# A change to a kernel

A Trainium2 kernel in Tile for eight cores. Each change is traced through the code before it is run; then its result is given, and at the end why.

## The inputs

From the reference program:

~~~python
kernel_name = 'mk_xattn_ffn_d1_seqx_r4_7411a9'
~~~

The reference program's inputs, by name, type and shape, before any split over the cores:

~~~text
x: bfloat16 [2, 512, 256]
ctx_1024: bfloat16 [2, 1024, 256]
L0_xattn_cos: bfloat16 [1024, 32]
L0_xattn_sin: bfloat16 [1024, 32]
L0_xattn_ln_lat_g: bfloat16 [256]
L0_xattn_ln_lat_b: bfloat16 [256]
L0_xattn_ln_ctx_g: bfloat16 [256]
L0_xattn_ln_ctx_b: bfloat16 [256]
L0_xattn_Wq: bfloat16 [256, 1024]
L0_xattn_Wkv: bfloat16 [256, 2048]
L0_xattn_Wo: bfloat16 [1024, 256]
L0_xattn_bo: bfloat16 [256]
L0_ffn_wg: bfloat16 [256, 8]
L0_ffn_W: bfloat16 [8, 256, 256]
L0_ffn_b: bfloat16 [8, 256]
~~~

## The kernel

This version passes the check below. Lines that stand in the diff are not repeated here, as marked.

~~~python
import numpy as np
import concourse.bass as bass
from concourse import mybir
from concourse.masks import make_identity
BF = mybir.dt.bfloat16
F32 = mybir.dt.float32
# ... lines 7 to 18 stand in the diff
E_HI = float(np.exp(np.float64(11.0 + SHIFT)))
E_LO = float(np.exp(np.float64(-11.0 + SHIFT)))
SCALE = 0.125
# ... lines 22 to 390 stand in the diff
                wo_mm(1)
                t.matmul(x1[:, 0:D], ones_row[:], bo_sb[:], start=False, stop=True)
                wu = big("wu2")
                warm(wu[:, 512:1024], 6)
                st2 = cp.tile([128, 6], F32, name="st2")
                mv2 = cp.tile([128, 2], F32, name="mv2")
                ln2 = cp.tile([128, 1], F32, name="ln2")
                rs2 = cp.tile([128, 1], F32, name="rs2")
                h_sb = cp.tile([128, D], BF, name="h_sb")
                x1s = cp.tile([128, D], F32, name="x1s")
                hT = cp.tile([128, 2, 128], BF, name="hT")
                v.bn_stats(st2[:], x1[:, 0:D])
                v.bn_aggr(mv2[:], st2[:])
                s.activation(ln2[:], mv2[:, 1:2], AF.Ln, bias=eps_c[:, 0:1])
                s.activation(rs2[:], ln2[:], AF.Exp, scale=-0.5)
                v.tensor_scalar(h_sb[:], x1[:, 0:D], mv2[:, 0:1], rs2[:], op0=OP.subtract, op1=OP.mult)
                s.copy(x1s[:], x1[:, 0:D])
                tp = one("htp", BF)
                for k in range(2):
                    t.transpose(tp[:, k * 128:(k + 1) * 128], h_sb[:, k * 128:(k + 1) * 128], ident[:])
                v.tensor_copy(hT[:].rearrange("p k n -> p (k n)"), tp[:, 0:256])
                lg = wu
                for k in range(2):
                    t.matmul(lg[:, 0:NE], hT[:, k], wg_sb[:, k], start=k == 0, stop=k == 1)
                ysb = cp.tile([128, NE * D], BF, name="ysb")
                for c in range(4):
                    for k in range(2):
                        t.matmul(ys[c // 2][:, (c % 2) * 512:(c % 2 + 1) * 512], hT[:, k], weT[:, k, c * 512:(c + 1) * 512], start=False, stop=k == 1)
                m8 = cp.tile([128, 8], F32, name="m8")
                i8 = cp.tile([128, 8], U32, name="i8")
                nm = cp.tile([128, 1], F32, name="nm")
                esum = cp.tile([128, 1], F32, name="esum")
                ej = cp.tile([128, NE], F32, name="ej")
                gate = cp.tile([128, 1], F32, name="gate")
                ohf = cp.tile([128, NE], F32, name="ohf")
                ohg = cp.tile([128, NE], F32, name="ohg")
                dg = cp.tile([128, NE, 128], BF, name="dg")
# ... lines 428 to 435 stand in the diff
                for e in range(NE):
                    v.tensor_scalar(dg[:, e], ident[:], ohf[:, e:e + 1], None, op0=OP.mult)
                for c in range(4):
                    sl = slice(c * 512, (c + 1) * 512)
                    if c == 2:
                        v.tensor_copy(ysb[:, sl], ys[c // 2][:, (c % 2) * 512:(c % 2 + 1) * 512])
                    else:
                        s.copy(ysb[:, sl], ys[c // 2][:, (c % 2) * 512:(c % 2 + 1) * 512])
                v.reciprocal(gate[:], esum[:])
                v.tensor_scalar(ohg[:], ohf[:], gate[:], None, op0=OP.mult)
                yo = one("yo")
                for e in range(NE):
                    t.matmul(yo[:, 0:D], dg[:, e], ysb[:, e * D:(e + 1) * D], start=e == 0, stop=e == NE - 1)
                loc = one("loc")
                t.matmul(loc[:, 0:NE], Lm[:], ohb[:], start=True, stop=False)
                for c in range(8):
                    t.matmul(loc[:, 0:NE], pm[:, c], oh_all[:, c], start=False, stop=c == 7)
                kj = cp.tile([128, NE], F32, name="kj")
# ... lines 454 to 463 stand in the diff
~~~

## The check

Each version is built for the chip and then run in the instruction-level simulator with its race detector on. The run must end, and the outputs must be finite and agree with the reference within bounds. A version can fail by a data race, a semaphore race, a deadlock, NaN or inf, wrong values, a read of memory that it has not written, or a refusal by the build. The simulator fills memory that was never written with NaN and refuses most reads of bytes that still belong to an earlier tile. Tile gives a tile its slot at its first write; tiles of one tag take their slots in the order in which the code first writes them, while other ready work may be reordered; a deadlock over slots is found when the kernel is built.

## Change 1, to the kernel above

~~~diff
--- before.py
+++ after.py
@@ -7,12 +7,8 @@
 U32 = mybir.dt.uint32
 AF = mybir.ActivationFunctionType
 OP = mybir.AluOpType
-AX = mybir.AxisListType
 ET = mybir.EngineType
 HD = 64
-HPC = 4
-N = 512
-S = 1024
 D = 256
 EPS = 1e-5
 SHIFT = -50.0
@@ -22,369 +18,331 @@
 NE = 8
 CAP = 128.0
 GROUPS = [list(range(8))]
+ALL = ("core_a", "core_b", "hbm")
 def input_shard_spec():
     return {
-        "ctx_1024": ("core_a", None, None),
-        "L0_xattn_Wq": (None, ("core_b", "hbm")),
+        "x": ("core_a", ("core_b", "hbm"), None),
+        "ctx_1024": ("core_a", ("core_b", "hbm"), None),
+        "L0_xattn_Wq": (None, ALL),
     }
 def kernel(tc, ins, outs):
     nc = tc.nc
     v, s, g, t, sy = nc.vector, nc.scalar, nc.gpsimd, nc.tensor, nc.sync
     out = outs[0]
-    x = ins["x"]
-    ctx = ins["ctx_1024"]
     Wkv = ins["L0_xattn_Wkv"]
     with tc.sbuf_pool(name="c", bufs=1) as cp, tc.sbuf_pool(name="w", bufs=2) as wp, \
             tc.psum_pool(name="ps", bufs=1) as pp:
         def big(name):
             return pp.tile([128, 1024], F32, name=name, tag="big", bufs=3)
+        def bigb(name):
+            return pp.tile([128, 2048], BF, name=name, tag="big", bufs=3)
         def one(name, dt=F32):
             return pp.tile([128, 512 if dt == F32 else 1024], dt, name=name, tag="one", bufs=2)
-        ctx_sb = cp.tile([128, 8, D], BF, name="ctx_sb")
-        x_sb = cp.tile([128, 4, D], BF, name="x_sb")
-        wk_sb = cp.tile([128, 2, 256], BF, name="wk_sb")
-        wv_sb = cp.tile([128, 2, 256], BF, name="wv_sb")
-        wq_sb = cp.tile([128, 2, 256], BF, name="wq_sb")
-        cs_sb = cp.tile([128, 2, 8, 32], BF, name="cs_sb")
+        x_sb = cp.tile([128, D], BF, name="x_sb")
+        ctx_sb = cp.tile([128, 2, D], BF, name="ctx_sb")
+        wk_sb = cp.tile([128, 2, 128], BF, name="wk_sb")
+        wv_sb = cp.tile([128, 2, 128], BF, name="wv_sb")
+        wq_sb = cp.tile([128, 2, 128], BF, name="wq_sb")
+        cs_sb = cp.tile([128, 2, 4, 2, 32], BF, name="cs_sb")
         gbr = cp.tile([8, 128], BF, name="gbr")
-        xo_sb = cp.tile([128, D], BF, name="xo_sb")
         wo_sb = cp.tile([128, 8, D], BF, name="wo_sb")
+        we_sb = [cp.tile([128, 4, 2, D], BF, name=f"we_sb{i}") for i in range(2)]
         weT = cp.tile([128, 2, NE * D], BF, name="weT")
         wg_sb = cp.tile([128, 2, NE], BF, name="wg_sb")
         bo_sb = cp.tile([1, D], BF, name="bo_sb")
         be_sb = cp.tile([1, NE * D], BF, name="be_sb")
         pid = sy.partition_id()
-        ctx_v = ctx[0, :, :].rearrange("(p t) d -> p t d", t=8)
-        s.dma_start(out=ctx_sb[:, 0:4], in_=ctx_v[:, 0:4])
+        s.dma_start(out=x_sb[:], in_=ins["x"][0, :, :])
+        s.dma_start(out=ctx_sb[:], in_=ins["ctx_1024"][0, :, :].rearrange("(p t) d -> p t d", t=2))
         s.preload_act_table_set("natural_log_exp_and_others")
-        s.dma_start(out=cs_sb[:, 0], in_=ins["L0_xattn_cos"][:, :].rearrange("(p t) c -> p t c", t=8))
-        s.dma_start(out=cs_sb[:, 1], in_=ins["L0_xattn_sin"][:, :].rearrange("(p t) c -> p t c", t=8))
-        s.dma_start(out=wq_sb[:], in_=ins["L0_xattn_Wq"][:, :].rearrange("(k p) c -> p k c", p=128))
-        s.dma_start(out=ctx_sb[:, 4:8], in_=ctx_v[:, 4:8])
-        xb = x[bass.ds(pid // 4, 1), :, :]
-        sy.dma_start(out=x_sb[:], in_=xb.rearrange("b (j p) d -> p (b j) d", p=128))
+        for a, nm in enumerate(("L0_xattn_cos", "L0_xattn_sin")):
+            s.dma_start(out=cs_sb[:, a], in_=ins[nm][:, :].rearrange("(g p t) c -> p g t c", g=4, t=2))
         wkv_v = Wkv[:, :].rearrange("(k p) c -> p k c", p=128)
-        off = (pid % 4) * 256
-        sy.dma_start(out=wk_sb[:], in_=wkv_v[:, :, bass.ds(off, 256)])
-        sy.dma_start(out=wv_sb[:], in_=wkv_v[:, :, bass.ds(off + 1024, 256)])
+        sy.dma_start(out=wk_sb[:], in_=wkv_v[:, :, bass.ds(pid * 128, 128)])
+        sy.dma_start(out=wq_sb[:], in_=ins["L0_xattn_Wq"][:, :].rearrange("(k p) c -> p k c", p=128))
+        sy.dma_start(out=wv_sb[:], in_=wkv_v[:, :, bass.ds(pid * 128 + 1024, 128)])
+        we_v = ins["L0_ffn_W"][:, :, :].rearrange("e (q p) h -> p e q h", p=128)
+        sy.dma_start(out=we_sb[0][:], in_=we_v[:, 0:4])
         for i, nm in enumerate(("L0_xattn_ln_lat_g", "L0_xattn_ln_lat_b", "L0_xattn_ln_ctx_g", "L0_xattn_ln_ctx_b")):
             g.dma_start(out=gbr[2 * i:2 * i + 2, :], in_=ins[nm][:].rearrange("(k p) -> k p", p=128))
-        for b in range(2):
-            sy.dma_start(out=xo_sb[b * 64:(b + 1) * 64, :], in_=x[b, bass.ds(pid * 64, 64), :])
-        sy.dma_start(out=wo_sb[:], in_=ins["L0_xattn_Wo"][:, :].rearrange("(k p) d -> p k d", p=128))
         sy.dma_start(out=wg_sb[:], in_=ins["L0_ffn_wg"][:, :].rearrange("(k p) e -> p k e", p=128))
         sy.dma_start(out=bo_sb[:], in_=ins["L0_xattn_bo"][:].rearrange("(o d) -> o d", o=1))
         sy.dma_start(out=be_sb[:], in_=ins["L0_ffn_b"][:, :].rearrange("(o e) d -> o (e d)", o=1))
-        we_v = ins["L0_ffn_W"][:, :, :].rearrange("e f h -> (e f) h")
-        for k in range(2):
-            sy.dma_start_transpose(out=weT[:, k], in_=we_v[:, k * 128:(k + 1) * 128])
+        def late_loads():
+            sy.dma_start(out=wo_sb[:], in_=ins["L0_xattn_Wo"][:, :].rearrange("(k p) d -> p k d", p=128))
+            sy.dma_start(out=we_sb[1][:], in_=we_v[:, 4:8])
         ident = cp.tile([128, 128], BF, name="ident")
-        make_identity(nc, ident[:])
         ones_row = cp.tile([1, 128], BF, name="ones_row")
-        v.memset(ones_row[:], 1.0)
         eps_c = cp.tile([128, 2], F32, name="eps_c")
-        v.memset(eps_c[:, 0:1], EPS)
-        v.memset(eps_c[:, 1:2], EPS * EPS)
-        va = cp.tile([128, 8, HPC, HD + 1], BF, name="va")
-        v.memset(va[:, :, :, HD:HD + 1], 1.0)
-        wsw = cp.tile([128, 2, HPC, HD], BF, name="wsw")
-        wk4 = wk_sb[:].rearrange("p k (h c) -> p k h c", h=HPC)
-        csx = cp.tile([128, 8, 2, 4, 32], BF, name="csx")
-        def cs_build(eng, a, half):
-            sl = slice(half * 4, half * 4 + 4)
-            src = cs_sb[:, a, sl].unsqueeze(2).to_broadcast([128, 4, 4, 32])
-            if eng is s:
-                s.copy(csx[:, sl, a], src)
-            else:
-                eng.tensor_copy(csx[:, sl, a], src)
-        cs_build(g, 0, 1)
-        cs_build(g, 1, 1)
-        g.tensor_copy(wsw[:, :, :, 32:64], wk4[:, :, :, 0:32])
-        g.tensor_scalar(wsw[:, :, :, 0:32], wk4[:, :, :, 32:64], -1.0, None, op0=OP.mult)
+        va = [cp.tile([128, 8, 2, HD + 1], BF, name=f"va{b}") for b in range(2)]
+        zw = cp.tile([128, 512], BF, name="zw")
+        wsw = cp.tile([128, 2, 2, HD], BF, name="wsw")
+        csx = cp.tile([128, 2, 2, 4, 4, 32], BF, name="csx")
+        cT = [cp.tile([128, 2, 512], BF, name=f"cT{i}") for i in range(2)]
         iota_e = cp.tile([128, NE], F32, name="iota_e")
         Lm = cp.tile([128, 128], BF, name="Lm")
         pmt = cp.tile([128, 16, 128], BF, name="pmt")
         pm = cp.tile([128, 8, 128], BF, name="pm")
-        g.iota(iota_e[:], pattern=[[1, NE]], base=0, channel_multiplier=0, allow_small_or_imprecise_dtypes=True)
-        g.memset(Lm[:], 0.0)
-        g.memset(Lm[0:64, 0:64], 1.0)
-        g.memset(Lm[64:128, 64:128], 1.0)
-        g.affine_select(out=Lm[:], in_=Lm[:], compare_op=OP.is_ge, fill=0.0, base=-1,
-                        pattern=[[1, 128]], channel_multiplier=-1)
-        g.memset(pmt[:], 0.0)
-        g.memset(pmt[0:64, :, 64:128], 1.0)
-        g.memset(pmt[0:64, 0:8, 0:64], 1.0)
-        g.memset(pmt[64:128, 0:8, 64:128], 1.0)
-        pid_g = g.partition_id()
-        g.tensor_copy(pm[:], pmt[:, bass.ds(8 - pid_g, 8), :])
-        st = cp.tile([128, 12, 6], F32, name="st")
-        mv = cp.tile([128, 12, 2], F32, name="mv")
-        lnv = cp.tile([128, 12], F32, name="lnv")
-        rs = cp.tile([128, 12], F32, name="rs")
-        ctxn = cp.tile([128, 8, D], BF, name="ctxn")
-        xn = cp.tile([128, 4, D], BF, name="xn")
-        ctxT = cp.tile([128, 2, S], BF, name="ctxT")
-        xT = cp.tile([128, 2, N], BF, name="xT")
-        cT = cp.tile([128, 2, S], BF, name="cT")
+        st = cp.tile([128, 3, 6], F32, name="st")
+        mv = cp.tile([128, 3, 2], F32, name="mv")
+        lnv = cp.tile([128, 3], F32, name="lnv")
+        rs = cp.tile([128, 3], F32, name="rs")
+        xn = cp.tile([128, 1, D], BF, name="xn")
+        ctxn = cp.tile([128, 2, D], BF, name="ctxn")
+        xTl = cp.tile([128, 2, 128], BF, name="xTl")
+        cTl = [cp.tile([128, 2, 128], BF, name=f"cTl{i}") for i in range(2)]
+        xall = cp.tile([128, 8, 2, 128], BF, name="xall")
+        call = [cp.tile([128, 8, 2, 128], BF, name=f"call{i}") for i in range(2)]
         gbf = cp.tile([128, 8], F32, name="gbf")
-        qT = cp.tile([128, 2, N], BF, name="qT")
-        kT = cp.tile([128, 2, S], BF, name="kT")
-        on = cp.tile([128, 4, HPC, HD], BF, name="on")
-        ot = [cp.tile([128, N], BF, name=f"ot{p}") for p in range(2)]
-        rcv = [cp.tile([128, 8, 64], BF, name=f"rcv{p}") for p in range(2)]
-        zw = cp.tile([128, 512], BF, name="zw")
-        v.memset(zw[:], 0.0)
+        qT = [cp.tile([128, 2, 256], BF, name=f"qT{n}") for n in range(2)]
+        kT = [[cp.tile([128, 512], BF, name=f"kT{b}{i}") for i in range(2)] for b in range(2)]
+        on = [[cp.tile([128, 2, 2, HD], BF, name=f"on{b}{n}") for n in range(2)] for b in range(2)]
+        ot = [cp.tile([128, 8, 64], BF, name=f"ot{n}") for n in range(2)]
+        rcv = [cp.tile([128, 8, 64], BF, name=f"rcv{n}") for n in range(2)]
+        oh_all = cp.tile([128, 8, NE], BF, name="oh_all")
+        ohb = cp.tile([128, NE], BF, name="ohb")
+        fin = cp.tile([128, D], BF, name="fin")
+        fin_all = [cp.tile([64, 8, D], BF, name=f"fin_all{b}") for b in range(2)]
         def warm(ps, n):
             for _ in range(n):
                 t.matmul(ps, zw[:, 0:128], zw[:], start=True, stop=True)
-        def stats(lo, hi):
-            for i in range(lo, hi + 1):
-                if i < hi:
-                    v.bn_stats(st[:, i], ctx_sb[:, i] if i < 8 else x_sb[:, i - 8])
-                if i > lo:
-                    v.bn_aggr(mv[:, i - 1], st[:, i - 1])
         def rstd(lo, hi, scale, col):
             s.activation(lnv[:, lo:hi], mv[:, lo:hi, 1], AF.Ln, scale=scale, bias=eps_c[:, col:col + 1])
             s.activation(rs[:, lo:hi], lnv[:, lo:hi], AF.Exp, scale=-0.5)
-        def norm(i):
-            src = ctx_sb[:, i] if i < 8 else x_sb[:, i - 8]
-            dst = ctxn[:, i] if i < 8 else xn[:, i - 8]
+        def norm(dst, src, i):
             v.tensor_scalar(dst, src, mv[:, i, 0:1], rs[:, i:i + 1], op0=OP.subtract, op1=OP.mult)
-        def transp(src, lo, hi, name):
-            tp = one(name, BF)
-            for i in range(lo, hi):
-                for k in range(2):
-                    c = k * 512 + (i - lo) * 128
-                    t.transpose(tp[:, c:c + 128], src[:, i, k * 128:(k + 1) * 128], ident[:])
-            return tp
-        def aff(eng, dst, src, gi, k):
+        def aff(dst, src, gi, k):
+            v.tensor_scalar(dst, src, gbf[:, gi + k:gi + k + 1], gbf[:, gi + 2 + k:gi + 3 + k], op0=OP.mult, op1=OP.add)
+        def cs_build(eng, a, i):
+            src = cs_sb[:, a, :, i].unsqueeze(2).to_broadcast([128, 4, 4, 32])
             if eng is s:
-                s.activation(dst, src, AF.Identity, scale=gbf[:, gi + k:gi + k + 1], bias=gbf[:, gi + 2 + k:gi + 3 + k])
+                s.copy(csx[:, i, a], src)
             else:
-                v.tensor_scalar(dst, src, gbf[:, gi + k:gi + k + 1], gbf[:, gi + 2 + k:gi + 3 + k], op0=OP.mult, op1=OP.add)
-        def cs_transp(half):
+                eng.tensor_copy(csx[:, i, a], src)
+        def cs_transp(i):
             cps = one("cps", BF)
             for a in range(2):
-                for i in range(4):
-                    c = a * 512 + i * 128
-                    t.transpose(cps[:, c:c + 128], csx[:, half * 4 + i, a].rearrange("p r c -> p (r c)"), ident[:])
+                for j in range(4):
+                    c = a * 512 + j * 128
+                    t.transpose(cps[:, c:c + 128], csx[:, i, a, j].rearrange("p r c -> p (r c)"), ident[:])
             return cps
-        def cs_evac(eng, half, cps):
-            dst, src = cT[:, :, half * 512:(half + 1) * 512], cps[:].rearrange("p (a n) -> p a n", a=2)
+        def transp(tp, c0, src):
+            for k in range(2):
+                t.transpose(tp[:, c0 + k * 128:c0 + (k + 1) * 128], src[:, k * 128:(k + 1) * 128], ident[:])
+        def we_transp(q, tp):
+            for k in range(2):
+                for e in range(2):
+                    for fq in range(2):
+                        c = k * 512 + e * 256 + fq * 128
+                        ee = 2 * q + e
+                        t.transpose(tp[:, c:c + 128], we_sb[ee // 4][:, ee % 4, fq, k * 128:(k + 1) * 128], ident[:])
+        def we_evac(eng, q, tp):
+            dst, src = weT[:, :, q * 512:(q + 1) * 512], tp[:, 0:1024].rearrange("p (k n) -> p k n", k=2)
             if eng is s:
                 s.copy(dst, src)
             else:
                 v.tensor_copy(dst, src)
-        def mm_k(p, c0, c1, kk):
-            n = c1 - c0
-            o = c0 % 512
+        def mm_k(b, i, kk):
             for w in range(2):
                 for k in range(2):
-                    lhs = wk_sb[:, k, p * 128:(p + 1) * 128] if w == 0 else wsw[:, k, 2 * p:2 * p + 2].rearrange("p h c -> p (h c)")
-                    t.matmul(kk[:, w * 512 + o:w * 512 + o + n], lhs, ctxT[:, k, c0:c1], start=k == 0, stop=k == 1)
-        def ev_k(p, c0, c1, kk, eng=None):
-            n = c1 - c0
-            o = c0 % 512
+                    lhs = wk_sb[:, k] if w == 0 else wsw[:, k].rearrange("p h c -> p (h c)")
+                    t.matmul(kk[:, w * 512:(w + 1) * 512], lhs, call[i][:, b * 4:(b + 1) * 4, k], start=k == 0, stop=k == 1)
+        def ev_k(b, i, kk, eng, parts=1):
+            n = 512 // parts
             t1 = wp.tile([128, 2, 512], BF, name="kt1", bufs=2)
-            for w in range(2):
-                v.tensor_tensor(t1[:, w, 0:n], kk[:, w * 512 + o:w * 512 + o + n], cT[:, w, c0:c1], op=OP.mult)
-            (eng or v).tensor_tensor(kT[:, p, c0:c1], t1[:, 0, 0:n], t1[:, 1, 0:n], op=OP.add)
-        def mm_q(p, n0, n1, ps):
-            for k in range(2):
-                t.matmul(ps, wq_sb[:, k, p * 128:(p + 1) * 128], xT[:, k, n0:n1], start=k == 0, stop=k == 1)
-        def mm_v(t0, ps):
-            for i in range(4):
-                for k in range(2):
-                    t.matmul(ps[:, i * 256:(i + 1) * 256], ctxT[:, k, (t0 + i) * 128:(t0 + i + 1) * 128], wv_sb[:, k], start=k == 0, stop=k == 1)
-        def ev_v(t0, ps):
-            v.tensor_copy(va[:, t0:t0 + 4, :, 0:HD], ps[:].rearrange("p (i h c) -> p i h c", i=4, h=HPC))
+            for q in range(parts):
+                sl = slice(q * n, (q + 1) * n)
+                for w in range(2):
+                    v.tensor_tensor(t1[:, w, sl], kk[:, w * 512 + q * n:w * 512 + (q + 1) * n], cT[i][:, w, sl], op=OP.mult)
+                eng.tensor_tensor(kT[b][i][:, sl], t1[:, 0, sl], t1[:, 1, sl], op=OP.add)
+        def mm_q(n, qq):
+            for b in range(2):
+                for k in range(2):
+                    t.matmul(qq[:, b * 256:(b + 1) * 256], wq_sb[:, k], xall[:, b * 4:(b + 1) * 4, k, n * 64:(n + 1) * 64], start=k == 0, stop=k == 1)
+        def ev_q(eng, n, qq):
+            dst = qT[n][:].rearrange("p b n -> p (b n)")
+            if eng is s:
+                s.copy(dst, qq[:, 0:512])
+            else:
+                v.tensor_copy(dst, qq[:, 0:512])
+        def mm_v(b, i, vv):
+            for gg in range(4):
+                for k in range(2):
+                    t.matmul(vv[:, gg * 128:(gg + 1) * 128], call[i][:, b * 4 + gg, k], wv_sb[:, k], start=k == 0, stop=k == 1)
+        def ev_v(eng, b, i, vv):
+            dst = va[b][:, i * 4:(i + 1) * 4, :, 0:HD]
+            src = vv[:, 0:512].rearrange("p (g h c) -> p g h c", g=4, h=2)
+            if eng is s:
+                s.copy(dst, src)
+            else:
+                v.tensor_copy(dst, src)
         P = {}
         O = {}
-        def qk(p, sp, nh):
+        cnt = {}
+        def qk(b, n, i, gp):
             ps = big("sps")
-            for i in range(2):
-                tt = sp * 2 + i
+            for u in range(2):
+                gg = gp * 2 + u
                 for h in range(2):
-                    c = h * 512 + i * 256
-                    t.matmul(ps[:, c:c + 256], kT[h * 64:(h + 1) * 64, p, tt * 128:(tt + 1) * 128],
-                             qT[h * 64:(h + 1) * 64, p, nh * 256:(nh + 1) * 256], start=True, stop=True)
-            p_sb = wp.tile([128, 2, 2, 256], BF, name="p_sb", bufs=10)
+                    c = h * 512 + u * 256
+                    t.matmul(ps[:, c:c + 256], kT[b][i][h * 64:(h + 1) * 64, gg * 128:(gg + 1) * 128],
+                             qT[n][h * 64:(h + 1) * 64, b], start=True, stop=True)
+            p_sb = wp.tile([128, 2, 2, 256], BF, name="p_sb", bufs=8)
             s.activation(p_sb[:].rearrange("p h i n -> p (h i n)"), ps[:], AF.Exp, scale=SCALE, bias=SHIFT)
-            P[p, sp, nh] = p_sb
-        def cl(p, sp, nh):
-            v.tensor_scalar(P[p, sp, nh][:], P[p, sp, nh][:], E_HI, E_LO, op0=OP.min, op1=OP.max)
-        cnt = {}
-        def av(p, sp, nh):
+            P[b, n, i, gp] = p_sb
+        def cl(key):
+            v.tensor_scalar(P[key][:], P[key][:], E_HI, E_LO, op0=OP.min, op1=OP.max)
+        def av(b, n, i, gp):
+            if (b, n) not in O:
+                O[b, n] = pp.tile([128, 4, HD + 1], F32, name="ops", tag="one", bufs=2)
+                cnt[b, n] = 0
             for h in range(2):
-                hh = 2 * p + h
-                if hh not in O:
-                    O[hh] = pp.tile([128, 4, HD + 1], F32, name="ops", tag="one", bufs=2)
+                for u in range(2):
+                    for jj in range(2):
+                        cnt[b, n] += 1
+                        t.matmul(O[b, n][:, jj * 2 + h], P[b, n, i, gp][:, h, u, jj * 128:(jj + 1) * 128], va[b][:, i * 4 + gp * 2 + u, h],
+                                 start=cnt[b, n] == 1, stop=cnt[b, n] == 32, skip_group_check=True)
+        def fin_o(b, n):
+            rz = wp.tile([128, 4, 1], F32, name="rz", bufs=2)
+            v.reciprocal(rz[:], O[b, n][:, :, HD:HD + 1])
+            v.tensor_tensor(on[b][n][:].rearrange("p j h d -> p (j h) d"), O[b, n][:, :, 0:HD], rz[:].to_broadcast([128, 4, HD]), op=OP.mult)
+        def otr(b, n, tp):
+            for jj in range(2):
+                t.transpose(tp[:, b * 1024 + jj * 128:b * 1024 + (jj + 1) * 128], on[b][n][:, jj].rearrange("p h d -> p (h d)"), ident[:])
+            v.tensor_copy(ot[n][:, b * 4:(b + 1) * 4].rearrange("p s f -> p (s f)"), tp[:, b * 1024:b * 1024 + 256])
+        with tc.manual_schedule(engines={ET.PE, ET.Activation, ET.DVE, ET.Pool}):
+            make_identity(nc, ident[:])
+            v.memset(zw[:], 0.0)
+            v.memset(ones_row[:], 1.0)
+            v.memset(eps_c[:, 0:1], EPS)
+            v.memset(eps_c[:, 1:2], EPS * EPS)
+            for b in range(2):
+                v.memset(va[b][:, :, :, HD:HD + 1], 1.0)
+            shared = [xall[:], call[0][:], call[1][:], rcv[0][:], rcv[1][:], oh_all[:], fin_all[0][:], fin_all[1][:]]
+            with tc.collective(replica_groups=GROUPS, shared_outs=shared, sems=8) as cc:
+                def bcast(i, dst, src):
+                    cc.remote_dma_broadcast_einops(dst[:], src, remote_sem=cc.sems[i], repeat="R p k n -> S p R k n")
+                    cc.wait_inc(cc.sems[i], 16, acquire=[dst[:]])
+                def a2a(n):
+                    cc.remote_dma_broadcast_einops(rcv[n][:], ot[n][:], remote_sem=cc.sems[3 + n], rearrange="R p S f -> S p R f")
+                    cc.wait_inc(cc.sems[3 + n], 16, acquire=[rcv[n][:]])
+                wu = big("wu")
+                warm(wu[:, 0:512], 8)
+                gps = one("gps", BF)
+                t.transpose(gps[:, 0:8], gbr[:], ident[0:8, 0:8])
+                cs_build(g, 0, 1)
+                cs_build(g, 1, 1)
+                v.bn_stats(st[:, 0], x_sb[:])
+                v.bn_stats(st[:, 1], ctx_sb[:, 0])
+                v.bn_aggr(mv[:, 0], st[:, 0])
+                rstd(0, 1, 1.0 + EPS, 1)
+                cs_build(s, 0, 0)
+                v.bn_stats(st[:, 2], ctx_sb[:, 1])
+                v.bn_aggr(mv[:, 1], st[:, 1])
+                v.bn_aggr(mv[:, 2], st[:, 2])
+                rstd(1, 3, 1.0, 0)
+                cs_build(s, 1, 0)
+                norm(xn[:, 0], x_sb[:], 0)
+                tpx = one("tpx", BF)
+                transp(tpx, 0, xn[:, 0])
+                v.tensor_copy(gbf[:], gps[:, 0:8])
+                norm(ctxn[:, 0], ctx_sb[:, 0], 1)
+                for k in range(2):
+                    aff(xTl[:, k], tpx[:, k * 128:(k + 1) * 128], 0, k)
+                bcast(0, xall, xTl[:])
+                norm(ctxn[:, 1], ctx_sb[:, 1], 2)
                 for i in range(2):
-                    for j in range(2):
-                        cnt[hh] = cnt.get(hh, 0) + 1
-                        t.matmul(O[hh][:, nh * 2 + j], P[p, sp, nh][:, h, i, j * 128:(j + 1) * 128], va[:, sp * 2 + i, hh],
-                                 start=cnt[hh] == 1, stop=cnt[hh] == 32, skip_group_check=True)
-        def fin_o(hh, j0, j1):
-            nj = j1 - j0
-            rz = wp.tile([128, 4, 1], F32, name="rz", bufs=4)
-            v.reciprocal(rz[:, 0:nj], O[hh][:, j0:j1, HD:HD + 1])
-            v.tensor_tensor(on[:, j0:j1, hh], O[hh][:, j0:j1, 0:HD], rz[:, 0:nj].to_broadcast([128, nj, HD]), op=OP.mult)
-        def otr(p, j0, j1, tp):
-            for j in range(j0, j1):
-                t.transpose(tp[:, j * 128:(j + 1) * 128], on[:, j, 2 * p:2 * p + 2].rearrange("p h d -> p (h d)"), ident[:])
-            v.tensor_copy(ot[p][:, j0 * 128:j1 * 128], tp[:, j0 * 128:j1 * 128])
-        def bigb(name):
-            return pp.tile([128, 2048], BF, name=name, tag="big", bufs=3)
-        def send(p, cc):
-            cc.remote_dma_broadcast_einops(rcv[p][:], ot[p][:].rearrange("p (s f) -> p s f", s=8), remote_sem=cc.sems[p],
-                                           rearrange="R p S f -> S p R f")
-            cc.wait_inc(cc.sems[p], 16, acquire=[rcv[p][:]])
-        oh_all = cp.tile([128, 8, NE], BF, name="oh_all")
-        ohb = cp.tile([128, NE], BF, name="ohb")
-        fin = cp.tile([128, D], BF, name="fin")
-        fin_all = [cp.tile([64, 8, D], BF, name=f"fin_all{b}") for b in range(2)]
-        ENG = {ET.PE, ET.Activation, ET.DVE, ET.Pool}
-        with tc.manual_schedule(engines={ET.PE, ET.Activation, ET.DVE}):
-            wu = big("wu")
-            warm(wu[:, 0:512], 10)
-            cs_build(s, 0, 0)
-            cs_build(s, 1, 0)
-            gps = one("gps", BF)
-            t.transpose(gps[:, 0:8], gbr[:], ident[0:8, 0:8])
-            cps0 = cs_transp(0)
-            stats(0, 4)
-            rstd(0, 4, 1.0, 0)
-            stats(8, 10)
-            rstd(8, 10, 1.0 + EPS, 1)
-            cs_evac(s, 0, cps0)
-            for i in range(4):
-                norm(i)
-            v.tensor_copy(gbf[:], gps[:, 0:8])
-            tpc = transp(ctxn, 0, 4, "tpc0")
-            norm(8)
-            norm(9)
-            tpx = transp(xn, 0, 2, "tpx0")
-            aff(s, ctxT[:, 0, 0:512], tpc[:, 0:512], 4, 0)
-            aff(v, ctxT[:, 1, 0:512], tpc[:, 512:1024], 4, 1)
-            aff(s, xT[:, 0, 0:256], tpx[:, 0:256], 0, 0)
-            aff(v, xT[:, 1, 0:256], tpx[:, 512:768], 0, 1)
-            kk = big("kk0")
-            qq = big("qq0")
-            mm_k(0, 0, 256, kk)
-            mm_q(0, 0, 256, qq[:, 0:256])
-            mm_k(0, 256, 512, kk)
-            ev_k(0, 0, 256, kk)
-            s.copy(qT[:, 0, 0:256], qq[:, 0:256])
-            qk(0, 0, 0)
-            stats(10, 12)
-            rstd(10, 12, 1.0 + EPS, 1)
-            ev_k(0, 256, 512, kk)
-            qk(0, 1, 0)
-            norm(10)
-            norm(11)
-            tpx = transp(xn, 2, 4, "tpx1")
-            aff(v, xT[:, 0, 256:512], tpx[:, 0:256], 0, 0)
-            aff(v, xT[:, 1, 256:512], tpx[:, 512:768], 0, 1)
-            mm_q(0, 256, 512, qq[:, 512:768])
-            cl(0, 0, 0)
-            v.tensor_copy(qT[:, 0, 256:512], qq[:, 512:768])
-            qk(0, 0, 1)
-            stats(4, 8)
-            rstd(4, 8, 1.0, 0)
-            cl(0, 1, 0)
-            qk(0, 1, 1)
-            for i in range(4, 8):
-                norm(i)
-            cps1 = cs_transp(1)
-            tpc = transp(ctxn, 4, 8, "tpc1")
-            cs_evac(v, 1, cps1)
-            for k in range(2):
-                aff(v, ctxT[:, k, 512:1024], tpc[:, k * 512:(k + 1) * 512], 4, k)
-            cl(0, 0, 1)
-            kk = big("kk1")
-            mm_k(0, 512, 768, kk)
-            mm_k(0, 768, 1024, kk)
-            ev_k(0, 512, 1024, kk)
-            qk(0, 2, 0)
-            cl(0, 1, 1)
-            vv = big("vv0")
-            mm_v(0, vv)
-            qk(0, 3, 0)
-            ev_v(0, vv)
-            av(0, 0, 0)
-            av(0, 1, 0)
-            cl(0, 2, 0)
-            vv = big("vv1")
-            mm_v(4, vv)
-            qk(0, 2, 1)
-            av(0, 0, 1)
-            av(0, 1, 1)
-            ev_v(4, vv)
-            cl(0, 3, 0)
-            kk = big("kk2")
-            mm_k(1, 0, 512, kk)
-            qk(0, 3, 1)
-            av(0, 2, 0)
-            ev_k(1, 0, 512, kk, g)
-            qq = big("qq1")
-            mm_q(1, 0, 512, qq[:, 0:512])
-            av(0, 3, 0)
-            v.tensor_copy(qT[:, 1], qq[:, 0:512])
-            cl(0, 2, 1)
-            qk(1, 0, 0)
-            fin_o(0, 0, 2)
-            fin_o(1, 0, 2)
-            av(0, 2, 1)
-            kk = big("kk3")
-            mm_k(1, 512, 1024, kk)
-            cl(0, 3, 1)
-            qk(1, 1, 0)
-            av(0, 3, 1)
-            ev_k(1, 512, 1024, kk, g)
-        with tc.collective(replica_groups=GROUPS, shared_outs=[rcv[0][:], rcv[1][:], oh_all[:], fin_all[0][:], fin_all[1][:]], sems=5) as cc:
-            with tc.manual_schedule(engines={ET.PE, ET.Activation, ET.DVE}):
-                fin_o(0, 2, 4)
-                fin_o(1, 2, 4)
-                qk(1, 2, 0)
-                cl(1, 0, 0)
-                tp = bigb("otp0")
-                otr(0, 0, 4, tp)
-                send(0, cc)
-                qk(1, 3, 0)
-                av(1, 0, 0)
-                cl(1, 1, 0)
-                qk(1, 0, 1)
-                av(1, 1, 0)
-                cl(1, 2, 0)
-                qk(1, 1, 1)
-                av(1, 2, 0)
-                cl(1, 3, 0)
-                qk(1, 2, 1)
-                av(1, 3, 0)
-                cl(1, 0, 1)
-                fin_o(2, 0, 2)
-                qk(1, 3, 1)
-                av(1, 0, 1)
-                fin_o(3, 0, 2)
-                cl(1, 1, 1)
-                av(1, 1, 1)
-                tp = bigb("otp1")
-                otr(1, 0, 2, tp)
-                cl(1, 2, 1)
-                av(1, 2, 1)
-                cl(1, 3, 1)
-                av(1, 3, 1)
-                fin_o(2, 2, 4)
-                fin_o(3, 2, 4)
-                otr(1, 2, 4, tp)
-                send(1, cc)
+                    tpc = one("tpc", BF)
+                    transp(tpc, 0, ctxn[:, i])
+                    for k in range(2):
+                        aff(cTl[i][:, k], tpc[:, k * 128:(k + 1) * 128], 4, k)
+                g.tensor_copy(wsw[:, :, :, 32:64], wk_sb[:].rearrange("p k (h c) -> p k h c", h=2)[:, :, :, 0:32])
+                g.tensor_scalar(wsw[:, :, :, 0:32], wk_sb[:].rearrange("p k (h c) -> p k h c", h=2)[:, :, :, 32:64], -1.0, None, op0=OP.mult)
+                for i in range(2):
+                    bcast(1 + i, call[i], cTl[i][:])
+                for i in range(2):
+                    cps = cs_transp(i)
+                    s.copy(cT[i][:], cps[:].rearrange("p (a n) -> p a n", a=2))
+                for q in range(2):
+                    tp = bigb("wtp")
+                    we_transp(q, tp)
+                    we_evac(v, q, tp)
+                g.iota(iota_e[:], pattern=[[1, NE]], base=0, channel_multiplier=0, allow_small_or_imprecise_dtypes=True)
+                g.memset(Lm[:], 1.0)
+                g.affine_select(out=Lm[:], in_=Lm[:], compare_op=OP.is_ge, fill=0.0, base=-1,
+                                pattern=[[1, 128]], channel_multiplier=-1)
+                g.memset(pmt[:, 0:8], 1.0)
+                g.memset(pmt[:, 8:16], 0.0)
+                wu = big("wu1")
+                warm(wu[:, 0:512], 8)
+                qq = big("qq0")
+                mm_q(0, qq)
+                ev_q(s, 0, qq)
+                kk = big("kk00")
+                mm_k(0, 0, kk)
+                ev_k(0, 0, kk, v, parts=2)
+                v.memset(wo_sb[0:1, 0, 0:1], 0.0)
+                v.memset(we_sb[1][0:1, 0, 0, 0:1], 0.0)
+                late_loads()
+                order = [(0, 0, 0, 0), (0, 0, 0, 1), (1, 0, 0, 0), (1, 0, 0, 1), (0, 0, 1, 0), (0, 0, 1, 1), (1, 0, 1, 0), (1, 0, 1, 1)]
+                order += [(b, 1, i, gp) for b in range(2) for i in range(2) for gp in range(2)]
+                L = len(order)
+                def f_k(b, i, eng, parts=1):
+                    kk = big("kk")
+                    mm_k(b, i, kk)
+                    ev_k(b, i, kk, eng, parts)
+                def f_v(b, i, eng):
+                    vv = big("vv")
+                    mm_v(b, i, vv)
+                    ev_v(eng, b, i, vv)
+                def f_q():
+                    qq = big("qq1")
+                    mm_q(1, qq)
+                    ev_q(v, 1, qq)
+                def f_send0():
+                    a2a(0)
+                def f_otr(b, n):
+                    if (n,) not in O:
+                        O[(n,)] = bigb("otp")
+                    otr(b, n, O[(n,)])
+                fills = {0: [lambda: f_k(1, 0, v)], 1: [lambda: f_v(0, 0, v)], 2: [lambda: f_k(0, 1, v)],
+                         3: [lambda: f_v(1, 0, v)], 4: [lambda: f_k(1, 1, g)],
+                         5: [lambda: f_v(0, 1, v)], 6: [f_q], 7: [lambda: f_v(1, 1, v)],
+                         9: [lambda: fin_o(0, 0), lambda: fin_o(1, 0)],
+                         10: [lambda: f_otr(0, 0), lambda: f_otr(1, 0), f_send0]}
+                avq = []
+                qk(*order[0])
+                qk(*order[1])
+                avd = 2
+                for m in range(L):
+                    for f in fills.get(m, []):
+                        f()
+                    if m + 2 < L:
+                        qk(*order[m + 2])
+                    cl(order[m])
+                    if m == 9:
+                        g.tensor_copy(pm[:], pmt[:, bass.ds(8 - g.partition_id(), 8), :])
+                    lag = avd if m < 12 else 1
+                    avq.append(order[m])
+                    while len(avq) >= lag and (len(avq) > 1 or m == L - 1 or lag == 1):
+                        av(*avq.pop(0))
+                while avq:
+                    av(*avq.pop(0))
+                tp1 = bigb("otp1")
+                for b in range(2):
+                    fin_o(b, 1)
+                    otr(b, 1, tp1)
+                a2a(1)
                 x1 = one("x1")
-                t.matmul(x1[:, 0:D], ident[:], xo_sb[:], start=True, stop=False)
-                def wo_mm(p):
-                    for gg in range(4):
-                        for b in range(2):
-                            t.matmul(x1[b * 64:(b + 1) * 64, 0:D], rcv[p][:, b * 4 + gg], wo_sb[:, 2 * gg + p], start=False, stop=False, skip_group_check=True)
+                t.matmul(x1[:, 0:D], ident[:], x_sb[:], start=True, stop=False)
+                def wo_mm(n):
+                    for r in range(8):
+                        t.matmul(x1[n * 64:(n + 1) * 64, 0:D], rcv[n][:, r], wo_sb[:, r], start=False, stop=False, skip_group_check=True)
                 wo_mm(0)
+                for q in range(2, 4):
+                    tp = bigb("wtp")
+                    we_transp(q, tp)
+                    we_evac(s if q == 2 else v, q, tp)
                 ys = [big("y0"), big("y1")]
                 for c in range(4):
                     t.matmul(ys[c // 2][:, (c % 2) * 512:(c % 2 + 1) * 512], ones_row[:], be_sb[:, c * 512:(c + 1) * 512], start=True, stop=False)
@@ -428,8 +386,8 @@
                 v.max(m8[:], lg[:, 0:NE])
                 v.max_index(i8[:], m8[:], lg[:, 0:NE])
                 v.tensor_scalar(ohb[:], iota_e[:], i8[:, 0:1], None, op0=OP.is_equal)
-                cc.remote_dma_broadcast_einops(oh_all[:], ohb[:], remote_sem=cc.sems[2], repeat="R p e -> S p R e")
-                cc.wait_inc(cc.sems[2], 16, acquire=[oh_all[:]])
+                cc.remote_dma_broadcast_einops(oh_all[:], ohb[:], remote_sem=cc.sems[5], repeat="R p e -> S p R e")
+                cc.wait_inc(cc.sems[5], 16, acquire=[oh_all[:]])
                 v.tensor_scalar(ohf[:], iota_e[:], i8[:, 0:1], None, op0=OP.is_equal)
                 v.tensor_scalar(nm[:], m8[:, 0:1], -1.0, None, op0=OP.mult)
                 s.activation(ej[:], lg[:, 0:NE], AF.Exp, bias=nm[:], accum_out=esum[:])
@@ -454,10 +412,11 @@
                 kg = cp.tile([128, 1], F32, name="kg")
                 v.scalar_tensor_tensor(kj[:], loc[:, 0:NE], CAP, ohg[:], op0=OP.is_lt, op1=OP.mult, accum_out=kg[:])
                 v.scalar_tensor_tensor(fin[:], yo[:, 0:D], kg[:], x1s[:], op0=OP.mult, op1=OP.add)
-            for b in range(2):
-                cc.remote_dma_broadcast_einops(fin_all[b][:], fin[b * 64:(b + 1) * 64, :], remote_sem=cc.sems[3 + b], repeat="R p f -> S p R f")
-            for b in range(2):
-                cc.wait_inc(cc.sems[3 + b], 16, acquire=[fin_all[b][:]])
+                for b in range(2):
+                    cc.remote_dma_broadcast_einops(fin_all[b][:], fin[b * 64:(b + 1) * 64, :], remote_sem=cc.sems[6 + b], repeat="R p f -> S p R f")
+                for b in range(2):
+                    cc.wait_inc(cc.sems[6 + b], 16, acquire=[fin_all[b][:]])
+        out_v = out[:, :, :].rearrange("b (j u i) f -> u i (b j) f", u=2, i=64)
         for b in range(2):
             eng = sy if b == 0 else s
-            eng.dma_start(out=out[b, :, :].rearrange("(c i) f -> i c f", i=64), in_=fin_all[b][:])
+            eng.dma_start(out=out_v[b], in_=fin_all[b][:])
~~~

### Trace

1. The hunks, in order.
   - Constants `AX`, `HPC`, `N`, `S` go; `ALL` comes; `x`, `ctx_1024` and `Wq` get new shard specs.
   - Loads: `x_sb` is [128,256], `ctx_sb` [128,2,256], weights have 128 columns, `cs_sb` is regrouped, `we_sb` replaces the transposing DMA, and `late_loads` is new.
   - Setup moves into one `tc.manual_schedule` that now includes Pool, with `tc.collective(..., sems=8)` nested in it.
   - New broadcasts: `xall` and `call[0..1]` on sems 0-2. The all-to-all `rcv[n]` is on sems 3-4.
   - Attention is rewritten over (b, n, i, gp), on tags `big` (3) and `one` (2), and `p_sb` bufs drop from 10 to 8.
   - `wo_mm` is split by token half, `oh_all` moves to sem 5, `fin` to sems 6-7, and the output view changes.

2. Shards. The old code took batch `pid // 4` and columns `(pid % 4) * 256`, so pid = 4·core_a + the rest. Now `x` gives 512/4 = 128 tokens, `ctx` 1024/4 = 256, and `Wq` 1024/8 = 128 columns. `bass.ds(pid * 128, 128)` and `pid * 128 + 1024` pick the matching two heads; the last core reads 1920..2047, inside 2048.

3. Do key order and rope order agree? `ctx_sb` uses "(p t)", so token = 256g + 2p + i. The cosine view "(g p t) c" has the same order. `csx[:, i, a, j]` has 4·32 = 128 columns, transposed to `cT[i][:, a, j*128+p]`, and `kT` columns come from `call[i][:, b*4:(b+1)*4, k]`, that is (g, p). `va[b][:, i*4+gg]` uses the same g. The orders agree.

4. Norm chain. `mv` slot 0 is x with scale 1+EPS and column 1, slots 1-2 are ctx with column 0, as in the old split. `gbf` is written before the first `aff`. `gbf` columns 0-3 serve x and 4-7 ctx. `zw`, `ones_row`, `eps_c`, `ident` are all written ahead of use in the block. Removed `xo_sb` is replaced by `x_sb`, which holds exactly this core's 128 tokens.

5. Tag `one`, two slots: gps s0, tpx s1, tpc s0, tpc s1, cps s0, cps s1. The first tpc needs `v.tensor_copy(gbf[:], gps[:, 0:8])`, written above it; the second needs the x `aff` pair, also above. Then O[0,0] and O[1,0]. At m the loop pops order[m-1]: m=1 pops order[0], m=8 pops order[7], m=9 pops order[8], the first write of O[0,1]. Fill 9 runs `fin_o(0, 0)` and `fin_o(1, 0)` earlier in the same trip, after their 32nd matmul at m=8. At m=12 the lag becomes 1: order[11] and order[12] go, and O[1,1] finds the second slot free. `x1` and `htp` follow both `fin_o(b, 1)`.

6. Tag `big`, three slots. Is one needed before its release appears in code order? wu, wtp, wtp, wu1, qq0, kk00 each end before three more start. In the loop every `sps` is read by its Exp directly after, each kk/vv/qq by its evacuation. `otp` at m=10 lives over two adjacent `otr` calls. At the end y0, y1 and wu2 hold exactly three, after both late wtp tiles were evacuated. No tile waits on a later release. `p_sb`: order[m+2] reuses the slot of order[m-6], popped at m-5.

7. Producers before readers in the loop. m=0: qk order[2] = (1,0,0,0) needs kT[1][0], fill 0. m=2: order[4] needs kT[0][1], fill 2. m=4: order[6] needs kT[1][1], fill 4. m=6: order[8] needs qT[1], fill 6. av: order[0] at m=1 after `f_v(0,0)`; order[2] at m=3 after `f_v(1,0)`; order[4] at m=5; order[6] at m=7. Each fill runs first in its trip.

8. PSUM bits. O[b,n] is 4·65·4 = 1040 bytes, one bank, and four regions share it. Start is only on count 1, and 4 visits × 8 matmuls = 32 gives stop. The Trainium skill's PSUM page says first_mm clears the bank's bits, and later matmuls overwrite where a bit is clear, so the other three regions begin clean. `mm_v` restarts per gg in one bank, but earlier groups are already complete and no longer add. `mm_k` keeps w in separate banks. The two heads of `qk` use different row tiles but banks h=0 and h=1. x1 starts over 128 rows, then `wo_mm` adds on rows n·64.

9. Token routing. `qT[n]` holds (core, 64) for batch b; `ot[n][:, b*4:(b+1)*4]` has slot S = 4b + core, so `rcv[n][:, R]` holds R's heads for half n of this core, matching `wo_sb[:, r]` rows 128r. x1 rows n·64 are half n. Output "b (j u i) f -> u i (b j) f" puts rank 4b+j, half u, at its token, and (b j) merges since 512 = 4·128.

10. Expert weights. tp column k·512 + e·256 + fq·128 holds transposed [f, h chunk k], at most 1024 bf16, one bank. weT columns q·512 equal expert·256 + f. Could the one-element memsets of `wo_sb` and `we_sb[1]` spoil data? `late_loads()` is traced after them and overwrites those bytes, so the write order is tracked. The q=2,3 transposes read after that load.

11. Capacity masks. `Lm` keeps n − p − 1 ≥ 0, strict order. `pmt[8-pid+c]` is 1 exactly for c < pid; indices run from 1 to 15. Tokens are now batch-major by pid, so the old 64-row blocks are no longer needed.

12. Semaphores and Pool. Eight sems, each with one broadcast round and one `wait_inc(…, 16)`, the same count that sem 2 had; none is shared. The receive buffers are listed in `shared` and have no earlier local use. If waits block Pool in order, all cores run the same order: bcast 0, then wsw, then bcast 1 and 2, whose sources come from PE and DVE, not from anything later on Pool. `ev_k(..., g)` reads only SBUF `t1` and writes `kT`; no PSUM operand reaches Pool.

13. Legality left over: `mm_k` and `mm_q` pass [128,4,128] and [128,4,64] moving operands against flat outputs of 512 and 256 columns. The Trainium skill's limit of 512 moving columns is met; on matching free shapes it does not say. SBUF falls in size for most tiles, with `p_sb` at 16 KiB, so space is ample.

14. Weighing: no fault was followed to a failure. The riskiest new access is `mm_q`/`mm_k` reading the remotely filled `xall` and `call`, closed by `cc.wait_inc(cc.sems[i], 16, acquire=[dst[:]])`. The residual doubt is the collective nested inside the manual schedule with Pool in it. The forecast is a pass.

Verdict before the run: it passes the check (chance of passing: 75 in 100).

### Result

The version passed the check.

## Why change 1 passed

A near version read memory that it had not written, or went out of bounds:

~~~text
concourse.bass_interp.WorkerFailure: Worker process crashed during simulation: 1 (exit code 1), 2 (exit code 1), 3 (exit code 1), 4 (exit code 1), 5 (exit code 1), 6 (exit code 1), 7 (exit code 1), 8 (exit code 1)
Worker 1 raised RuntimeError: Attempt to read data for sbuf tensor qT1_163 (id: 48) accessed memory that's uninitialized
(The other workers' errors are in this exception's `raised`, and on stderr.)
~~~

From that version to this one:

~~~diff
--- before.py
+++ after.py
@@ -308,5 +308,5 @@
                 fills = {0: [lambda: f_k(1, 0, v)], 1: [lambda: f_v(0, 0, v)], 2: [lambda: f_k(0, 1, v)],
                          3: [lambda: f_v(1, 0, v)], 4: [lambda: f_k(1, 1, g)],
-                         5: [lambda: f_v(0, 1, v)], 6: [lambda: f_v(1, 1, v)], 7: [f_q],
+                         5: [lambda: f_v(0, 1, v)], 6: [f_q], 7: [lambda: f_v(1, 1, v)],
                          9: [lambda: fin_o(0, 0), lambda: fin_o(1, 0)],
                          10: [lambda: f_otr(0, 0), lambda: f_otr(1, 0), f_send0]}
~~~

The tightest ordering is in the loop. In each trip the fills run first, and then `qk(*order[m + 2])` is issued two positions ahead. `order[8]` is `(0, 1, 0, 0)`, the first tile with n = 1, so its `qk` reads `qT[1]` in trip m = 6. The printed line `6: [f_q]` puts `mm_q(1, qq)` and `ev_q(v, 1, qq)` ahead of that read in the same trip, so Tile records a read after a write and makes the matmul wait.

The near version had `7: [f_q]`. There `qk` of `order[8]` was traced in trip 6 with no earlier writer of `qT[1]`, so nothing held it. The message says so: `qT1_163` "accessed memory that's uninitialized". Tile orders accesses as the code traces them; it does not move a later writer ahead of an earlier reader.

The entry that gave way loses nothing. `f_v(1, 1, v)` in trip 7 still precedes `av` of `order[6]`, which is popped in trip 7 and is the first to read `va[1]` for i = 1.

The rule comes from the code's trace order and the message. The passing simulator run does not settle what a chip would do.

The trace in hindsight. Step 7 decided it: it placed `order[8]` at m = 6 behind the fill of the same trip, exactly the spot where the near version broke. Step 14 nevertheless named the remote reads of `xall` and `call` as the riskiest access.

Step 5 is false in "after their 32nd matmul at m=8": that holds for O[1,0], while O[0,0] gets its 32nd from `order[5]`, popped at m = 6. Both still precede fill 9.

The pass settles, for the simulator, the doubts about the collective nested in the manual schedule and the operand shapes of step 13. Step 12's conditional about waits blocking Pool does not arise: `cc.wait_inc` by default holds no engine, and later accesses of the acquired buffers wait. Step 13 left its shape question open. Its "SBUF falls in size for most tiles" overstates: split tiles such as `kT` and `va` keep their total, `call` takes twice what `ctxT` took, and `we_sb` adds 8 KiB; the space still suffices.

To carry over. When a change issues a consumer some positions ahead in a software-pipelined loop, compute for each fill the trip in which its first reader is traced, look-ahead included, and check that the fill comes no later and before that reader within the trip.
